# Start-up phase reworked: aggregate evacuation split between ScalarE and VectorE for sets 2 to 13, and the first convolution's input products divided between GpSimd and VectorE

A Trainium2 kernel in raw Bass, reviewed for correctness before it was run.

## The reference

~~~python
import numpy as np
import jax
import jax.numpy as jnp
def _softmax(x, axis=-1):
    return jax.nn.softmax(x, axis=axis)
def _gelu(x):
    return jax.nn.gelu(x, approximate=True)
def _silu(x):
    return jax.nn.silu(x)
def _sigmoid(x):
    return jax.nn.sigmoid(x)
def _layernorm(x, axis=-1, eps=1e-05):
    m = jnp.mean(x, axis=axis, keepdims=True)
    v = jnp.var(x, axis=axis, keepdims=True)
    return (x - m) / jnp.sqrt(v + eps)
def _scatter_add(tgt, idx, src, axis=0):
    return tgt.at[idx].add(src)
def _segment_sum(src, seg, n):
    return jax.ops.segment_sum(src, seg, n)
kernel_name = 'mk_cond_resid_d4_seqx_r2_3bbf1d'
def setup_inputs(seed: int=0):
    np.random.seed(seed)
    _w = jnp.asarray
    def _rec_inputs():
        import jax
        import jax.numpy as jnp
        _rk = jax.random.key(seed)
        x = -0.000125 + 0.9999 * jax.random.normal(jax.random.fold_in(_rk, 1), (128, 128, 2048), jnp.float32)
        _lenS = 128 - jax.random.randint(jax.random.fold_in(_rk, 7), (128,), 0, max(1, 128 // 4) + 1, jnp.int32)
        _lenS2 = 128 - jax.random.randint(jax.random.fold_in(_rk, 8), (128,), 0, max(1, 128 // 4) + 1, jnp.int32)
        cond_128 = 0.0061147 + 1.02565 * jax.random.normal(jax.random.fold_in(_rk, 11), (128, 128), jnp.float32)
        fside_S_0 = -0.022604 + 0.987366 * jax.random.normal(jax.random.fold_in(_rk, 12), (128,), jnp.float32)
        return (x, cond_128, fside_S_0)
    x, cond_128, fside_S_0 = _rec_inputs()
    def _L0_cond_setup():
        import jax, jax.numpy as jnp
        import numpy as np
        from jax import lax
        N, C_IN, L = (32, 128, 2048)
        C_OUT, K, GROUPS = (128, 9, 4)
        C_DIM, PAD, STRIDE = (128, 4, 1)
        key = jax.random.key(seed)
        k1, k2, k3, k4, k5 = jax.random.split(key, 5)
        x = jax.random.normal(k1, (N, C_IN, L), dtype=jnp.float32)
        c = jax.random.normal(k2, (N, C_DIM), dtype=jnp.float32)
        weight = jax.random.normal(k3, (C_OUT, C_IN // GROUPS, K), dtype=jnp.float32)
        c_weight = jax.random.normal(k4, (C_OUT, C_DIM), dtype=jnp.float32)
        bias = jax.random.normal(k5, (C_OUT,), dtype=jnp.float32)
        return {'x': x, 'c': c, 'weight': weight, 'c_weight': c_weight, 'bias': bias}
    _L0_cond_all = _L0_cond_setup()
    _L0_cond_in = {k: v for k, v in _L0_cond_all.items() if k in ('weight', 'c_weight')}
    del _L0_cond_all
    def _L1_cond_setup():
        import jax, jax.numpy as jnp
        import numpy as np
        K = 8
        T = 1.0
        D_EMBD = 128
        IN_C = 128
        OUT_C = 128
        BS = 32
        H = 2048
        HID = 128
        key = jax.random.key(seed)
        ks = jax.random.split(key, 10)
        s = lambda fan_in: 1.0 / np.sqrt(fan_in)
        return {'x': jax.random.normal(ks[0], (BS, IN_C, H), dtype=jnp.float32), 'embedding': jax.random.normal(ks[1], (BS, D_EMBD), dtype=jnp.float32), 'W0': jax.random.normal(ks[2], (D_EMBD, HID), dtype=jnp.float32) * s(D_EMBD), 'b0': jnp.zeros((HID,), dtype=jnp.float32), 'W1': jax.random.normal(ks[3], (HID, HID), dtype=jnp.float32) * s(HID), 'b1': jnp.zeros((HID,), dtype=jnp.float32), 'W2': jax.random.normal(ks[4], (HID, K), dtype=jnp.float32) * s(HID), 'b2': jnp.zeros((K,), dtype=jnp.float32), 'weight': jax.random.normal(ks[5], (K, OUT_C, IN_C, 1), dtype=jnp.float32) * s(IN_C), 'bias_k': jax.random.normal(ks[6], (K, OUT_C), dtype=jnp.float32) * 0.1}
    _L1_cond_all = _L1_cond_setup()
    _L1_cond_in = {k: v for k, v in _L1_cond_all.items() if k in ('W0', 'b0', 'W1', 'b1', 'W2', 'b2', 'weight', 'bias_k')}
    del _L1_cond_all
    def _L2_cond_setup():
        import jax, jax.numpy as jnp
        import numpy as np
        from jax import lax
        N, C_IN, L = (32, 128, 2048)
        C_OUT, K, GROUPS = (128, 9, 4)
        C_DIM, PAD, STRIDE = (128, 4, 1)
        key = jax.random.key(seed)
        k1, k2, k3, k4, k5 = jax.random.split(key, 5)
        x = jax.random.normal(k1, (N, C_IN, L), dtype=jnp.float32)
        c = jax.random.normal(k2, (N, C_DIM), dtype=jnp.float32)
        weight = jax.random.normal(k3, (C_OUT, C_IN // GROUPS, K), dtype=jnp.float32)
        c_weight = jax.random.normal(k4, (C_OUT, C_DIM), dtype=jnp.float32)
        bias = jax.random.normal(k5, (C_OUT,), dtype=jnp.float32)
        return {'x': x, 'c': c, 'weight': weight, 'c_weight': c_weight, 'bias': bias}
    _L2_cond_all = _L2_cond_setup()
    _L2_cond_in = {k: v for k, v in _L2_cond_all.items() if k in ('weight', 'c_weight')}
    del _L2_cond_all
    def _L3_cond_setup():
        import jax, jax.numpy as jnp
        import numpy as np
        K = 8
        T = 1.0
        D_EMBD = 128
        IN_C = 128
        OUT_C = 128
        BS = 32
        H = 2048
        HID = 128
        key = jax.random.key(seed)
        ks = jax.random.split(key, 10)
        s = lambda fan_in: 1.0 / np.sqrt(fan_in)
        return {'x': jax.random.normal(ks[0], (BS, IN_C, H), dtype=jnp.float32), 'embedding': jax.random.normal(ks[1], (BS, D_EMBD), dtype=jnp.float32), 'W0': jax.random.normal(ks[2], (D_EMBD, HID), dtype=jnp.float32) * s(D_EMBD), 'b0': jnp.zeros((HID,), dtype=jnp.float32), 'W1': jax.random.normal(ks[3], (HID, HID), dtype=jnp.float32) * s(HID), 'b1': jnp.zeros((HID,), dtype=jnp.float32), 'W2': jax.random.normal(ks[4], (HID, K), dtype=jnp.float32) * s(HID), 'b2': jnp.zeros((K,), dtype=jnp.float32), 'weight': jax.random.normal(ks[5], (K, OUT_C, IN_C, 1), dtype=jnp.float32) * s(IN_C), 'bias_k': jax.random.normal(ks[6], (K, OUT_C), dtype=jnp.float32) * 0.1}
    _L3_cond_all = _L3_cond_setup()
    _L3_cond_in = {k: v for k, v in _L3_cond_all.items() if k in ('W0', 'b0', 'W1', 'b1', 'W2', 'b2', 'weight', 'bias_k')}
    del _L3_cond_all
    return {'x': x, 'cond_128': cond_128, 'fside_S_0': fside_S_0, 'L0_cond_weight': _L0_cond_in['weight'], 'L0_cond_c_weight': _L0_cond_in['c_weight'], 'L1_cond_W0': _L1_cond_in['W0'], 'L1_cond_b0': _L1_cond_in['b0'], 'L1_cond_W1': _L1_cond_in['W1'], 'L1_cond_b1': _L1_cond_in['b1'], 'L1_cond_W2': _L1_cond_in['W2'], 'L1_cond_b2': _L1_cond_in['b2'], 'L1_cond_weight': _L1_cond_in['weight'], 'L1_cond_bias_k': _L1_cond_in['bias_k'], 'L2_cond_weight': _L2_cond_in['weight'], 'L2_cond_c_weight': _L2_cond_in['c_weight'], 'L3_cond_W0': _L3_cond_in['W0'], 'L3_cond_b0': _L3_cond_in['b0'], 'L3_cond_W1': _L3_cond_in['W1'], 'L3_cond_b1': _L3_cond_in['b1'], 'L3_cond_W2': _L3_cond_in['W2'], 'L3_cond_b2': _L3_cond_in['b2'], 'L3_cond_weight': _L3_cond_in['weight'], 'L3_cond_bias_k': _L3_cond_in['bias_k']}
def reference(x, cond_128, fside_S_0, L0_cond_weight, L0_cond_c_weight, L1_cond_W0, L1_cond_b0, L1_cond_W1, L1_cond_b1, L1_cond_W2, L1_cond_b2, L1_cond_weight, L1_cond_bias_k, L2_cond_weight, L2_cond_c_weight, L3_cond_W0, L3_cond_b0, L3_cond_W1, L3_cond_b1, L3_cond_W2, L3_cond_b2, L3_cond_weight, L3_cond_bias_k):
    import jax
    import jax.numpy as jnp
    def _L0_cond_ref(x, c, weight, c_weight, bias):
        import jax, jax.numpy as jnp
        import numpy as np
        from jax import lax
        N, C_IN, L = (32, 128, 2048)
        C_OUT, K, GROUPS = (128, 9, 4)
        C_DIM, PAD, STRIDE = (128, 4, 1)
        out = lax.conv_general_dilated(x, weight, window_strides=(STRIDE,), padding=[(PAD, PAD)], dimension_numbers=('NCH', 'OIH', 'NCH'), feature_group_count=GROUPS)
        ctx = jnp.einsum('nd,od->no', c, c_weight)
        out = out + ctx[:, :, None] + bias[None, :, None]
        return out
    def _L1_cond_ref(x, embedding, W0, b0, W1, b1, W2, b2, weight, bias_k):
        import jax, jax.numpy as jnp
        import numpy as np
        K = 8
        T = 1.0
        D_EMBD = 128
        IN_C = 128
        OUT_C = 128
        BS = 32
        H = 2048
        HID = 128
        h = jax.nn.gelu(embedding @ W0 + b0, approximate=False)
        h = jax.nn.gelu(h @ W1 + b1, approximate=False)
        att = jax.nn.softmax((h @ W2 + b2) / T, axis=-1)
        agg_w = jnp.einsum('bk,koi->boi', att, weight[..., 0])
        agg_b = att @ bias_k
        out = jnp.einsum('boi,bih->boh', agg_w, x) + agg_b[:, :, None]
        return out
    def _L2_cond_ref(x, c, weight, c_weight, bias):
        import jax, jax.numpy as jnp
        import numpy as np
        from jax import lax
        N, C_IN, L = (32, 128, 2048)
        C_OUT, K, GROUPS = (128, 9, 4)
        C_DIM, PAD, STRIDE = (128, 4, 1)
        out = lax.conv_general_dilated(x, weight, window_strides=(STRIDE,), padding=[(PAD, PAD)], dimension_numbers=('NCH', 'OIH', 'NCH'), feature_group_count=GROUPS)
        ctx = jnp.einsum('nd,od->no', c, c_weight)
        out = out + ctx[:, :, None] + bias[None, :, None]
        return out
    def _L3_cond_ref(x, embedding, W0, b0, W1, b1, W2, b2, weight, bias_k):
        import jax, jax.numpy as jnp
        import numpy as np
        K = 8
        T = 1.0
        D_EMBD = 128
        IN_C = 128
        OUT_C = 128
        BS = 32
        H = 2048
        HID = 128
        h = jax.nn.gelu(embedding @ W0 + b0, approximate=False)
        h = jax.nn.gelu(h @ W1 + b1, approximate=False)
        att = jax.nn.softmax((h @ W2 + b2) / T, axis=-1)
        agg_w = jnp.einsum('bk,koi->boi', att, weight[..., 0])
        agg_b = att @ bias_k
        out = jnp.einsum('boi,bih->boh', agg_w, x) + agg_b[:, :, None]
        return out
    x = x + _L0_cond_ref(x, cond_128, L0_cond_weight, L0_cond_c_weight, fside_S_0)
    x = x + _L1_cond_ref(x, cond_128, L1_cond_W0, L1_cond_b0, L1_cond_W1, L1_cond_b1, L1_cond_W2, L1_cond_b2, L1_cond_weight, L1_cond_bias_k)
    x = x + _L2_cond_ref(x, cond_128, L2_cond_weight, L2_cond_c_weight, fside_S_0)
    x = x + _L3_cond_ref(x, cond_128, L3_cond_W0, L3_cond_b0, L3_cond_W1, L3_cond_b1, L3_cond_W2, L3_cond_b2, L3_cond_weight, L3_cond_bias_k)
    return x
_drawn_inputs = setup_inputs
def setup_inputs(seed=0):
    import zlib
    import numpy as np
    out = dict(_drawn_inputs(seed))
    spreads = {'L1_cond_b0': (0.0, 0.611),
     'L1_cond_b1': (0.0, 0.436),
     'L1_cond_b2': (0.0, 0.346),
     'L3_cond_b0': (0.0, 0.53),
     'L3_cond_b1': (0.0, 0.357),
     'L3_cond_b2': (0.0, 0.275)}
    factors = {'L1_cond_bias_k': 35.953, 'L3_cond_bias_k': 64.0}
    for name, (base, spread) in spreads.items():
        noise = np.random.default_rng([zlib.crc32(name.encode()), seed]).standard_normal(out[name].shape)
        drawn = base * np.exp(spread * noise) if base else spread * noise
        out[name] = jnp.asarray(drawn.astype(out[name].dtype))
    for name, factor in factors.items():
        out[name] = (out[name] * factor).astype(out[name].dtype)
    return out
~~~

## The kernel before

This version passed the check below.

Parts that the change does not touch are left out, as marked.

~~~python
from contextlib import ExitStack
import concourse.bass as bass
from concourse import mybir
F32 = mybir.dt.float32
ALU = mybir.AluOpType
ACT = mybir.ActivationFunctionType
AX = mybir.AxisListType
P = 128
GROUPS = 4
CG = P // GROUPS
PH = 4
PAR = 2
BLOCK = PH * PAR
BANK = 512
PB = 2
PRODUCTS = 4
SPREAD = 4
WARMING = 8
EYE_ROW = 1
ONLY_EVEN, BOTH, SIGNED, ONLY_ODD = range(PRODUCTS)
PROD_ORDER = (BOTH, SIGNED, ONLY_EVEN, ONLY_ODD)
A, B_HALF = 0, 1
LOWER, UPPER = slice(0, P // 2), slice(P // 2, P)
LEADING, TRAILING = (0, 1), (2, 3)
CONV_SIGNALS = 8
COPIES = 3
def conditioned_layers(nc, x, wide, bias_k, b2, experts, expert_rows, conv_w, out):
    B, C, L = x.shape
    PAIRS = B // PB
    EXPERTS = bias_k.shape[0]
    R = L // BLOCK
    ROW = R + 1
    XROW = L + BLOCK
    T = PB * ROW
    HALF = PH * T + 1
    SLICE = P * P // PH
    SETS = SLICE // BANK
    LEAD = 2
    assert C == P and B == P and PB * R == BANK and PAR * R == BANK and PAIRS > 4
    mix_dram = [nc.dram_tensor(f"mix_dram{m}", (B, P * P), F32).ap() for m in range(2)]
    with ExitStack() as ctx:
        def sb(name, shape, dtype=F32):
            return ctx.enter_context(nc.sbuf_tensor(name, shape, dtype))
        def sem(name):
            return ctx.enter_context(nc.semaphore(name))
# ... lines 46 to 64 left out
        psum = ctx.enter_context(nc.psum_tensor("psum", [P, 2, 4, BANK], F32))
# ... lines 66 to 77 left out
        AHEAD = 14
        home_of = list(range(10)) + [0, 1, 4, 5, 10, 11]
        LAST_IN_SHARED, LAST_IN_Y, LAST_IN_DIFF = ((6, 7), (10, 11)), ((2, 3), (12, 13)), (8, 9)
        ATT_BANK = ((A, 0), (A, 1))
# ... lines 82 to 95 left out
        x2_clear = sem("x2_clear")
        edges_clear = sem("edges_clear")
        rows_loaded = [sem(f"rows_loaded{m}") for m in range(2)]
        experts_loaded = [sem(f"experts_loaded{m}") for m in range(2)]
# ... lines 100 to 104 left out
        mlp_act = sem("mlp_act")
        max_ready = sem("max_ready")
        att_ready = sem("att_ready")
        att_t_ready = sem("att_t_ready")
        ctx_pe = sem("ctx_pe")
        beta_ready = sem("beta_ready")
        through_pe = sem("through_pe")
        blended = sem("blended")
        bias_pe = sem("bias_pe")
        bias_ready = sem("bias_ready")
        agg_pe = sem("agg_pe")
        agg_taken = {"act": sem("agg_taken_act"), "dve": sem("agg_taken_dve")}
        agg_stored = [sem(f"agg_stored{j}") for j in range(2 * SETS)]
        picked = sem("picked")
        x_loaded = sem("x_loaded")
        diff_ready = [sem(f"diff_ready{v}") for v in range(2)]
        conv_done = [sem(f"conv_done{v}") for v in range(2)]
        shared_ready = [sem(f"shared_ready{v}") for v in range(2)]
        sums_taken = [sem(f"sums_taken{v}") for v in range(2)]
        y_ready = [sem(f"y_ready{v}") for v in range(2)]
        mix_loaded = [sem(f"mix_loaded{m}") for m in range(2)]
        mix_done = [sem(f"mix_done{m}") for m in range(2)]
        x2_ready = sem("x2_ready")
        x2_upper = sem("x2_upper")
        out_upper = sem("out_upper")
        agg_part = sem("agg_part")
        sums_part = sem("sums_part")
        y_part = sem("y_part")
        out_ready = sem("out_ready")
        out_stored = [sem(f"out_stored{b}") for b in range(PB)]
        SMALL_LOADS = 16 * 2
        MIX_LOADS = 16 * PH
        def half_of(j):
            return A if j == 1 else j % 2
        HALVED = (2, 3, 4, 5, 6)
        def taken(j):
            return agg_taken["act"], j + 1
        def upper_taken(j):
            return agg_taken["dve"], HALVED.index(j) + 1
        def same_home_before(j):
            return max(k for k in range(j) if home_of[k] == home_of[j])
        def load_x_on(queue, n):
            for b in range(PB):
                queue.dma_start(xin[:, b * XROW + PH:b * XROW + PH + L], x[PB * n + b]).then_inc(x_loaded, 16)
        def load_mix_on(queue, m, n, home=None):
            home = m if home is None else home
            src = mix_dram[m].rearrange("b (g i o) -> i b g o", g=GROUPS, i=CG)
            for r in range(PH):
                queue.dma_start(mixw[home][CG * r:CG * (r + 1)], src[:, bass.ds(PB * n, PB)]
                                ).then_inc(mix_loaded[home], 16)
# ... lines 155 to 163 left out
        def has_front(i):
            return not (whole(i) and i >= PAIRS)
        def has_middle(i):
            return not (whole(i) and not 1 <= i <= PAIRS)
        def has_back(i):
            return not (whole(i) and i < 2)
        def has_next(i):
            return not (whole(i) and i + 1 >= PAIRS)
        def diff_of(v, kind):
            if v == 0:
                return diff0[:, PROD_ORDER.index(kind)]
            return {BOTH: diff2[:, 0], SIGNED: diff2[:, 1], ONLY_EVEN: diff0[:, 0], ONLY_ODD: diff0[:, 1]}[kind]
        def x2_of(b, phases):
            into = x2[:].rearrange("p (j c) -> p j c", j=PAR)[:, :, 0:PH * T]
            into = into.rearrange("p j (r b m) -> p j r b m", r=PH, b=PB)[:, :, phases, b, 0:R]
            return into, psum[:, b, :, :].rearrange("p r (j m) -> p j r m", j=PAR)[:, :, phases]
        def out_of(b, phases):
            return (outb[:, b, :].rearrange("p (m j r) -> p m j r", j=PAR, r=PH)[:, :, :, phases],
# ... lines 182 to 184 left out
        def _(sp):
            def load_taps(v):
                for d, into in enumerate((prod_w[v][:, ONLY_EVEN], centre_taps[v], prod_w[v][:, ONLY_ODD])):
                    sp.dma_start(into, conv_w[v][:, d]).then_inc(taps_loaded[v], 16)
            def load_rows(m):
                sp.wait_ge(rows_clear[m], 1)
                for at, given in ((slice(0, P, SPREAD), slice(0, P // SPREAD)),
                                  (slice(EYE_ROW, P, CG), slice(P // SPREAD, P // SPREAD + PH))):
                    into = rows[m][at, :].rearrange("q (n c) -> q n c", n=SETS)
                    sp.dma_start(into, expert_rows[m][:, given].rearrange("n q c -> q n c")
                                 ).then_inc(rows_loaded[m], 16)
            def columns_of(m, j):
# ... lines 197 to 202 left out
            def store_agg(j):
                m, part = divmod(j, SETS)
                sp.wait_ge(*taken(j))
                if j in HALVED:
                    sp.wait_ge(*upper_taken(j))
                if j == AHEAD:
                    sp.wait_ge(agg_part, 1)
                sp.dma_start(columns_of(m, part), homes[home_of[j]]).then_inc(agg_stored[j], 16)
            for j in range(SETS):
                store_agg(j)
            load_taps(1)
            sp.wait_ge(taps_ready, 1)
            for j in range(SETS):
                sp.wait_ge(agg_stored[j], 16)
            load_mix_on(sp, 0, 0)
            sp.wait_ge(diff_ready[0], PRODUCTS)
            load_x_on(sp, 1)
            for j in range(SETS, AHEAD):
                store_agg(j)
            def step(i):
                if whole(i) and i == 0:
                    for j in range(AHEAD, 2 * SETS):
                        store_agg(j)
                if whole(i) and i == 1:
                    for j in range(SETS, 2 * SETS):
                        sp.wait_ge(agg_stored[j], 16)
                    sp.wait_ge(taps_ready, 2)
                    load_mix_on(sp, 1, 0)
                if whole(i) and i == PAIRS:
                    sp.wait_ge(mix_done[0], PB * PAIRS)
                    load_mix_on(sp, 1, PAIRS - 1, home=0)
                if has_back(i):
# ... lines 235 to 242 left out
                    if has_front(i):
                        sp.wait_ge(mix_done[1], PB * (i - 1))
                        load_mix_on(sp, 1, i - 1)
                if not (whole(i) and i + 2 >= PAIRS):
                    sp.wait_ge(diff_ready[0], PRODUCTS * (i + 2))
                    load_x_on(sp, i + 2)
                if has_next(i):
# ... lines 250 to 253 left out
                sp.wait_ge(out_stored[b], 16 * (PAIRS + b))
        @block.gpsimd
        def _(pool):
            pool.memset(rows[1], 0.0).then_inc(rows_clear[1], 1)
            for b in range(PB):
                pool.memset(xin[:, b * XROW:b * XROW + PH], 0.0)
                e = pool.memset(xin[:, b * XROW + PH + L:(b + 1) * XROW], 0.0)
            e.then_inc(edges_clear, 1)
            pool.memset(x2[:], 0.0).then_inc(x2_clear, 1)
            pool.wait_ge(par_loaded, 16)
            step = [0]
            def done(ins):
                step[0] += 1
                ins.then_inc(taps_step, 1)
                pool.wait_ge(taps_step, step[0])
            for v in range(2):
                middle = centre_taps[v]
                w = prod_w[v]
                pool.wait_ge(taps_loaded[v], 16 * 3)
                if v == 1:
                    pool.wait_ge(diff_ready[0], PRODUCTS)
                for s in range(PH):
                    centre = middle[:, s, CG * s:CG * (s + 1)]
                    pool.tensor_tensor(centre, centre, small_eye, ALU.add)
                done(pool.tensor_tensor(w[:, SIGNED], w[:, ONLY_EVEN], w[:, ONLY_ODD], ALU.add))
                pool.tensor_scalar(middle, middle, 0.5, None, ALU.mult)
                done(pool.tensor_scalar(w[:, SIGNED], w[:, SIGNED], 0.5, None, ALU.mult))
                done(pool.tensor_tensor(w[:, BOTH], w[:, SIGNED], middle, ALU.add))
                pool.tensor_tensor(w[:, SIGNED], middle, w[:, SIGNED], ALU.subtract).then_inc(taps_ready, 1)
        @block.tensor
        def _(pe):
            pe.wait_ge(blank, 1)
            for _ in range(WARMING):
                pe.matmul(psum[:, B_HALF, 3, 0:B], hid[0]["att_t"][:], hid[0]["att_t"][:], start=True, stop=True)
            pe.wait_ge(par_loaded, 16)
            pe.wait_ge(filled, 1)
            for m in range(2):
                pe.matmul(psum[:, A, m, 0:B], par[m]["w0"], emb_sb, start=True, stop=True).then_inc(mlp_pe, 1)
            for v in range(2):
                pe.matmul(psum[:, A, 2 + v, 0:B], ctx_sb[v], emb_sb, start=True, stop=True).then_inc(ctx_pe, 1)
            for m in range(2):
                pe.wait_ge(mlp_act, 1 + m)
                pe.matmul(psum[:, A, m, 0:B], par[m]["w1"], hid[m]["h"][:], start=True, stop=True).then_inc(mlp_pe, 1)
            pe.wait_ge(small_loaded, SMALL_LOADS)
            for m in range(2):
# ... lines 299 to 318 left out
            def finish_bias(m):
                pe.wait_ge(blended, m + 1)
                into = psum[:, B_HALF, 2 * m, 0:B]
                pe.matmul(into, hid[m]["h"][:], eye_sb, start=True, stop=False)
                pe.matmul(into, eye_sb, hid[m]["beta"][:], start=False, stop=False)
                pe.matmul(into, bias_k_sb[:, m, :], hid[m]["att_t"][0:CG, :], start=False, stop=True
                          ).then_inc(bias_pe, 1)
            def aggregate(m, j, half):
# ... lines 327 to 334 left out
            bias_through_experts(1)
            pe.wait_ge(*taken(0))
            aggregate(0, 1, half_of(1))
            finish_bias(0)
            finish_bias(1)
            pe.wait_ge(*taken(1))
            aggregate(0, 2, half_of(2))
            pe.wait_ge(bias_ready, 2)
            aggregate(0, 3, half_of(3))
            for j in range(4, AHEAD):
                if j == SETS:
                    pe.wait_ge(rows_loaded[1], 16 * 2)
                pe.wait_ge(*taken(j - 2))
                if j - 2 in HALVED:
                    pe.wait_ge(*upper_taken(j - 2))
                aggregate(j // SETS, j % SETS, half_of(j))
            def nothing():
                pass
            def conv_tile(v, kind, half, s, g, cols, start=False, stop=False):
                at = slice(CG * g, CG * (g + 1))
                moving = diff_of(v, kind).rearrange("p (s b m) -> p s b m", s=PH, b=PB)[at, s, :, 0:R]
                return pe.matmul(psum[cols, half, g, :], prod_w[v][at, kind, s, cols], moving,
                                 start=start, stop=stop, skip_group_check=True)
            def wide_set(v, kind, half, s, groups, start=False, stop=False):
                for g in groups:
                    for cols in (LOWER, UPPER):
                        mm = conv_tile(v, kind, half, s, g, cols, start, stop)
                return mm
            def divided_set(v, s, groups, halves):
                for g in groups:
                    mm = conv_tile(v, ONLY_EVEN, halves[0], s, g, LOWER, stop=s == 1)
                    other = conv_tile(v, ONLY_ODD, halves[1], s + 2, g, UPPER)
                return mm
            def conv(v, n, a_free, b_free, diffs, late, halves=(A, B_HALF), second=nothing, odd=None):
                A, B_HALF = halves
                sem_a, count_a = a_free
                pe.wait_ge(taps_ready, v + 1)
                pe.wait_ge(diff_ready[v], diffs[0])
                pe.wait_ge(sem_a, count_a)
                wide_set(v, BOTH, A, 0, LEADING, start=True)
                late()
                wide_set(v, BOTH, A, 1, LEADING)
                wide_set(v, BOTH, A, 0, TRAILING, start=True)
                second()
                wide_set(v, BOTH, A, 2, LEADING)
                wide_set(v, BOTH, A, 1, TRAILING)
                wide_set(v, BOTH, A, 3, LEADING).then_inc(conv_done[v], 1)
                wide_set(v, BOTH, A, 2, TRAILING)
                sem_b, count_b = b_free
                pe.wait_ge(diff_ready[v], diffs[1])
                pe.wait_ge(sem_b, count_b)
                wide_set(v, SIGNED, B_HALF, 0, LEADING, start=True)
                wide_set(v, BOTH, A, 3, TRAILING).then_inc(conv_done[v], 1)
                for s in range(1, PH):
                    mm = wide_set(v, SIGNED, B_HALF, s, LEADING)
                    if s == PH - 1:
                        mm.then_inc(conv_done[v], 1)
                    wide_set(v, SIGNED, B_HALF, s - 1, TRAILING, start=s == 1)
                pe.wait_ge(diff_ready[v], diffs[2])
                pe.wait_ge(shared_ready[v], COPIES * n + 1)
                wide_set(v, ONLY_EVEN, A, 3, LEADING)
                wide_set(v, SIGNED, B_HALF, 3, TRAILING).then_inc(conv_done[v], 1)
                wide_set(v, ONLY_EVEN, A, 2, LEADING)
                wide_set(v, ONLY_EVEN, A, 3, TRAILING)
                pe.wait_ge(shared_ready[v], COPIES * n + 2)
                if odd is not None:
                    pe.wait_ge(diff_ready[v], odd)
                divided_set(v, 0, LEADING, halves)
                wide_set(v, ONLY_EVEN, A, 2, TRAILING)
                divided_set(v, 1, LEADING, halves).then_inc(conv_done[v], 1)
                pe.wait_ge(shared_ready[v], COPIES * n + 3)
                divided_set(v, 0, TRAILING, halves)
                wide_set(v, ONLY_ODD, B_HALF, 0, LEADING)
                divided_set(v, 1, TRAILING, halves).then_inc(conv_done[v], 1)
                wide_set(v, ONLY_ODD, B_HALF, 1, LEADING, stop=True).then_inc(conv_done[v], 1)
                wide_set(v, ONLY_ODD, B_HALF, 0, TRAILING)
            def conv_tail(v, half=B_HALF):
                wide_set(v, ONLY_ODD, half, 1, TRAILING, stop=True).then_inc(conv_done[v], 1)
            def mix_set(m, half, b, g, rows_at, home=None):
                home = m if home is None else home
                for r in rows_at:
                    at = slice(CG * r, CG * (r + 1))
                    for cols in (LOWER, UPPER):
                        mm = pe.matmul(psum[cols, half, r, :], mixw[home][at, b, g, cols], y[home][at, :, g, b, :],
                                       start=g == 0, stop=g == GROUPS - 1)
                return mm
            def mix(m, n, a_free, a_free_trailing, b_free, late, parts=False):
                if parts:
                    pe.wait_ge(y_part, 2)
                else:
                    pe.wait_ge(y_ready[m], 2 * n + 2)
                pe.wait_ge(mix_loaded[m], MIX_LOADS * (n + 1))
                pe.wait_ge(*a_free)
                mix_set(m, A, 0, 0, LEADING)
                late()
                mix_set(m, A, 0, 1, LEADING)
                pe.wait_ge(*a_free_trailing)
# ... lines 432 to 434 left out
                for g in range(2, GROUPS):
                    mix_set(m, A, 0, g, LEADING)
                    mix_set(m, A, 0, g - 1, TRAILING)
                pe.wait_ge(*b_free)
                mix_set(m, B_HALF, 1, 0, LEADING)
                mix_set(m, A, 0, GROUPS - 1, TRAILING).then_inc(mix_done[m], 1)
                for g in range(1, GROUPS):
                    mix_set(m, B_HALF, 1, g, LEADING)
                    mix_set(m, B_HALF, 1, g - 1, TRAILING)
            def half_mix(b, home, late, second=nothing):
                mix_set(1, b, b, 0, LEADING, home)
                late()
                mix_set(1, b, b, 1, LEADING, home)
                second()
                mix_set(1, b, b, 0, TRAILING, home)
                for g in range(2, GROUPS):
                    mix_set(1, b, b, g, LEADING, home)
                    mix_set(1, b, b, g - 1, TRAILING, home)
            def half_mix_tail(b, home):
                mix_set(1, b, b, GROUPS - 1, TRAILING, home).then_inc(mix_done[1], 1)
            def mix_tail(m):
                mix_set(m, B_HALF, 1, GROUPS - 1, TRAILING).then_inc(mix_done[m], 1)
            def front(i):
                if whole(i) and i == 0:
                    conv(0, 0, taken(AHEAD - 2), taken(AHEAD - 1), (1, 2, 4), nothing)
                else:
                    conv(0, i, (x2_ready, PB * (i - 1) + 1), (x2_ready, PB * (i - 1) + 2),
                         (PRODUCTS * i + (1 if whole(i) and i == 1 else 3),
                          PRODUCTS * i + (2 if whole(i) and i == 1 else 4),
                          PRODUCTS * i + (3 if whole(i) and i == 1 else 4)), lambda: mix_tail(0),
                         odd=PRODUCTS * i + 4 if whole(i) and i == 1 else None)
            def last(i):
                n = i - 2
                if has_front(i):
                    mix(1, n, (sums_taken[0], COPIES * i + 1), (sums_taken[0], COPIES * i + 2),
                        (sums_taken[0], COPIES * i + 3), lambda: conv_tail(0))
            def last_two():
                n = PAIRS - 1
                pe.wait_ge(y_ready[1], 2 * n)
                pe.wait_ge(mix_loaded[1], MIX_LOADS * n)
                pe.wait_ge(x2_ready, PB * PAIRS - 1)
                half_mix(0, 1, lambda: mix_tail(0))
                pe.wait_ge(x2_upper, 1)
                conv(1, n, (x2_ready, PB * PAIRS), (out_ready, PB * (n - 1) + 1),
                     (PRODUCTS * n + 1, PRODUCTS * n + 3, PRODUCTS * n + 4), lambda: half_mix_tail(0, 1),
                     halves=(B_HALF, A), odd=PRODUCTS * n + 5, second=lambda: pe.wait_ge(diff_ready[1], PRODUCTS * n + 2))
                pe.wait_ge(sums_taken[1], COPIES * n + 1)
                half_mix(1, 1, lambda: conv_tail(1, A), lambda: pe.wait_ge(sums_taken[1], COPIES * n + 2))
                pe.wait_ge(y_ready[1], 2 * n + 3)
                pe.wait_ge(mix_loaded[0], MIX_LOADS * (PAIRS + 1))
                half_mix(0, 0, lambda: half_mix_tail(1, 1), lambda: pe.wait_ge(y_ready[1], 2 * n + 4))
                pe.wait_ge(out_ready, PB * n)
                half_mix(1, 0, lambda: half_mix_tail(0, 0))
                half_mix_tail(1, 0)
            def middle(i):
                n = i - 1
                diffs = (PRODUCTS * n + 1, PRODUCTS * n + 2, PRODUCTS * n + 4)
                if has_back(i):
                    conv(1, n, (out_ready, PB * (i - 2) + 1), (out_ready, PB * (i - 2) + 2), diffs,
                         lambda: mix_tail(1))
                else:
                    conv(1, n, (sums_taken[0], COPIES * i + 2), (sums_taken[0], COPIES * i + 3), diffs,
                         lambda: conv_tail(0))
            def first_mix(i):
                if whole(i) and i == 0:
                    mix(0, 0, (agg_part, 1), taken(AHEAD), taken(AHEAD + 1), nothing, parts=True)
                else:
                    mix(0, i, (sums_taken[1], COPIES * (i - 1) + 1), (sums_taken[1], COPIES * (i - 1) + 2),
                        (sums_taken[1], COPIES * (i - 1) + 3), lambda: conv_tail(1))
            def step(i):
                if has_front(i):
                    front(i)
                if whole(i) and i == 0:
                    conv_tail(0)
                    for j in range(AHEAD, 2 * SETS):
                        pe.wait_ge(sums_taken[0], 2 + j - AHEAD)
                        aggregate(j // SETS, j % SETS, half_of(j))
                if whole(i) and i >= PAIRS:
# ... lines 513 to 523 left out
        def _(act):
# ... lines 525 to 554 left out
            def take_sums(v, n, halves=(A, B_HALF), home=None):
                A, B_HALF = halves
# ... lines 557 to 574 left out
                act.wait_ge(conv_done[v], done + 5)
                nc.scalar.copy(into[:, 0, 0:2], psum[:, A, 0:2, :]).then_inc(sums_taken[v], 1)
                act.wait_ge(conv_done[v], done + 6)
                nc.scalar.copy(into[:, 0, 2:4], psum[:, A, 2:4, :]).then_inc(sums_taken[v], 1)
                if whole(n) and v == 1 and n == PAIRS - 1:
                    act.wait_ge(conv_done[v], done + 7)
                    nc.scalar.copy(into[:, 1, 0:2], psum[:, B_HALF, 0:2, :]).then_inc(sums_taken[v], 1)
                    act.wait_ge(conv_done[v], done + 8)
                    nc.scalar.copy(into[:, 1, 2:4], psum[:, B_HALF, 2:4, :]).then_inc(sums_taken[v], 1)
                    return
                if whole(n) and v == 0 and n == 0:
                    act.wait_ge(conv_done[v], 7)
                    nc.scalar.copy(into[:, 1, 0:2], psum[:, B_HALF, 0:2, :]).then_inc(sums_part, 1)
                    act.wait_ge(conv_done[v], 8)
                    nc.scalar.copy(into[:, 1, 2:4], psum[:, B_HALF, 2:4, :]).then_inc(sums_taken[v], 1)
                    return
                act.wait_ge(conv_done[v], done + 8)
                nc.scalar.copy(into[:, 1], psum[:, B_HALF, :, :]).then_inc(sums_taken[v], 1)
            def give_out(i, b, phases=slice(0, PH)):
                n = i - 2
# ... lines 595 to 598 left out
            def step(i):
# ... lines 600 to 611 left out
                if whole(i) and i == 0:
                    for j in range(AHEAD, 2 * SETS):
                        take_agg(j)
                if whole(i) and i >= PAIRS:
                    give_out(i, 0)
                    if i == PAIRS:
                        take_sums(1, PAIRS - 1, halves=(B_HALF, A), home=0)
                        give_out(i, 1)
                    else:
                        give_out(i, 1, phases=slice(0, PH // 2))
                        act.wait_ge(out_ready, PB * PAIRS)
# ... lines 623 to 630 left out
                if has_front(i):
                    if whole(i) and i == 0:
                        act.wait_ge(x2_clear, 1)
                    for b in range(PB):
                        act.wait_ge(mix_done[0], PB * i + b + 1)
                        phases = slice(0, PH // 2 if whole(i) and i == PAIRS - 1 and b == 1 else PH)
                        nc.scalar.activation(*x2_of(b, phases), ACT.Identity, bias=bias_now[:, 2 * PB + b, 0:1]
                                             ).then_inc(x2_ready, 1)
            pipeline(act, step)
        @block.vector
        def _(dve):
            chain = [0]
            def link(ins):
                chain[0] += 1
                ins.then_inc(dve_step, 1)
                dve.wait_ge(dve_step, chain[0])
            def diff_of_xin(n, kinds):
                dve.wait_ge(x_loaded, 16 * PB * (n + 1))
                eighths = xin[:].rearrange("p (m c) -> p c m", c=BLOCK)
                at = [eighths[:, PH * (q % 2):PH * (q % 2 + 1), q // 2:q // 2 + T - 1] for q in range(4)]
                make_diffs(0, at, kinds, lambda kind: diff_of(0, kind).rearrange(
                    "p (s c) -> p s c", s=PH)[:, :, 0:T - 1])
            def diff_of_x2(n, kinds):
                dve.wait_ge(x2_ready, PB * (n + 1))
                if whole(n) and n == 0:
                    for j in LAST_IN_DIFF:
                        dve.wait_ge(agg_stored[j], 16)
                size = PH * T - 1
                at = [x2[:, start:start + size] for start in (HALF - 1, 0, HALF, 1)]
                make_diffs(1, at, kinds, lambda kind: diff_of(1, kind)[:, 0:size])
            def make_diffs(v, at, kinds, into):
                for kind in kinds:
                    in0, in1, op = {ONLY_EVEN: (at[0], at[2], ALU.subtract), BOTH: (at[1], at[2], ALU.add),
                                    SIGNED: (at[2], at[1], ALU.subtract), ONLY_ODD: (at[3], at[1], ALU.subtract)}[kind]
                    nc.vector.tensor_tensor(into(kind), in0, in1, op).then_inc(diff_ready[v], 1)
            nc.vector.memset(hid[0]["att_t"][:], 0.0).then_inc(blank, 1)
            nc.vector.memset(ones[:], 1.0)
            nc.vector.memset(bias_k_sb[:], 0.0).then_inc(filled, 1)
            nc.vector.memset(rows[0], 0.0).then_inc(rows_clear[0], 1)
            for m in range(2):
                link(nc.vector.memset(hid[m]["att"][:], 0.0))
                link(nc.vector.memset(hid[m]["att"][:, 0, EYE_ROW:EYE_ROW + 1], 1.0))
            nc.vector.memset(bias_table[:, 0:LEAD * PB, :], 0.0)
            link(nc.vector.memset(bias_table[:, LEAD * PB + B:, :], 0.0))
            dve.wait_ge(par_loaded, 16)
            for v in range(2):
                dve.wait_ge(ctx_pe, v + 1)
                nc.vector.tensor_scalar(hid[v]["beta"][:], psum[:, A, 2 + v, 0:B], fside_sb, None, ALU.add
                                        ).then_inc(beta_ready, 1)
            for m in range(2):
# ... lines 681 to 683 left out
            for m in range(2):
                h = hid[m]
                dve.wait_ge(mlp_act, 5 + m)
                link(nc.vector.reciprocal(h["inv"][:], h["sum"][:]))
                nc.vector.tensor_scalar(h["att"][:, :, 0], h["exp"][:], h["inv"][:], None, ALU.mult).then_inc(att_ready, 1)
            for m in range(2):
                dve.wait_ge(mlp_pe, 7 + m)
                half, bank = ATT_BANK[m]
                nc.vector.tensor_copy(hid[m]["att_t"][:], psum[:, half, bank, 0:B]).then_inc(att_t_ready, 1)
            for m in range(2):
                dve.wait_ge(through_pe, m + 1)
                link(nc.vector.tensor_tensor(
                    weighted[m], psum[:, B_HALF, 2 * m:2 * m + 2, :].rearrange("p n (k o) -> p (n k) o", o=P),
                    hid[m]["att"][:, :, 0:1].to_broadcast([P, EXPERTS, P]), ALU.mult))
                nc.vector.tensor_reduce(hid[m]["h"][:], weighted[m].rearrange("p k o -> p o k"), AX.X, ALU.add
                                        ).then_inc(blended, 1)
            for m in range(2):
                dve.wait_ge(bias_pe, m + 1)
                nc.vector.tensor_copy(bias_table[:, LEAD * PB:LEAD * PB + B, m], psum[:, B_HALF, 2 * m, 0:B]
                                      ).then_inc(bias_ready, 1)
            for j in HALVED:
                dve.wait_ge(agg_pe, j + 1)
                nc.vector.tensor_copy(homes[home_of[j]][:, PH // 2:PH], psum[:, half_of(j), PH // 2:PH, :]
                                      ).then_inc(agg_taken["dve"], 1)
            dve.wait_ge(edges_clear, 1)
            diff_of_xin(0, (BOTH, SIGNED, ONLY_EVEN, ONLY_ODD))
            def outputs(v, n, home=None):
                home = v if home is None else home
                flat = y[home][:].rearrange("p j g b m -> p j (g b m)")
                kept = shared[v][:].rearrange("p j g c -> p j (g c)")
                dve.wait_ge(shared_ready[v], COPIES * n + 3)
                if whole(n) and v == 0 and n == 0:
                    lead, trail = slice(0, GROUPS // 2 * BANK), slice(GROUPS // 2 * BANK, GROUPS * BANK)
                    dve.wait_ge(sums_taken[v], 1)
                    nc.vector.tensor_tensor(flat[:, 0, lead], flat[:, 0, lead], kept[:, 1, lead], ALU.subtract
                                            ).then_inc(y_part, 1)
                    dve.wait_ge(sums_taken[v], 2)
                    nc.vector.tensor_tensor(flat[:, 0, trail], flat[:, 0, trail], kept[:, 1, trail], ALU.subtract
                                            ).then_inc(y_ready[v], 1)
                    dve.wait_ge(sums_part, 1)
                    nc.vector.tensor_tensor(flat[:, 1, lead], flat[:, 1, lead], kept[:, 0, lead], ALU.add
                                            ).then_inc(y_part, 1)
                    dve.wait_ge(sums_taken[v], 3)
                    nc.vector.tensor_tensor(flat[:, 1, trail], flat[:, 1, trail], kept[:, 0, trail], ALU.add
                                            ).then_inc(y_ready[v], 1)
                    return
                if whole(n) and v == 1 and n == PAIRS - 1:
                    mid = GROUPS // 2 * BANK
                    dve.wait_ge(sums_taken[v], COPIES * n + 1)
                    nc.vector.tensor_tensor(flat[:, 0, 0:mid], flat[:, 0, 0:mid], kept[:, 1, 0:mid], ALU.subtract
                                            ).then_inc(y_ready[v], 1)
                    dve.wait_ge(sums_taken[v], COPIES * n + 2)
                    nc.vector.tensor_tensor(flat[:, 0, mid:], flat[:, 0, mid:], kept[:, 1, mid:], ALU.subtract
                                            ).then_inc(y_ready[v], 1)
                    dve.wait_ge(sums_taken[v], COPIES * n + 3)
                    nc.vector.tensor_tensor(flat[:, 1, 0:mid], flat[:, 1, 0:mid], kept[:, 0, 0:mid], ALU.add
                                            ).then_inc(y_ready[v], 1)
                    dve.wait_ge(sums_taken[v], COPIES * n + 4)
                    nc.vector.tensor_tensor(flat[:, 1, mid:], flat[:, 1, mid:], kept[:, 0, mid:], ALU.add
                                            ).then_inc(y_ready[v], 1)
                    return
                dve.wait_ge(sums_taken[v], COPIES * n + 2)
                nc.vector.tensor_tensor(flat[:, 0], flat[:, 0], kept[:, 1], ALU.subtract).then_inc(y_ready[v], 1)
                dve.wait_ge(sums_taken[v], COPIES * n + 3)
                nc.vector.tensor_tensor(flat[:, 1], flat[:, 1], kept[:, 0], ALU.add).then_inc(y_ready[v], 1)
            def last_diffs():
                n = PAIRS - 1
# ... lines 751 to 756 left out
                for at in (slice(0, mid), slice(mid, size)):
                    if at.start:
                        dve.wait_ge(x2_upper, 1)
                    nc.vector.tensor_tensor(diff_of(1, BOTH)[:, at], x2[:, at], x2[:, HALF + at.start:HALF + at.stop],
                                            ALU.add).then_inc(diff_ready[1], 1)
                diff_of_x2(n, (SIGNED, ONLY_EVEN, ONLY_ODD))
            def last_out():
# ... lines 764 to 798 left out
def kernel(x, cond_128, fside_S_0, L0_cond_weight, L0_cond_c_weight, L1_cond_W0, L1_cond_b0, L1_cond_W1, L1_cond_b1,
# ... lines 800 to 806 left out
    def give(name, a):
        a = np.ascontiguousarray(a)
        arrays[name] = a
        return nc.dram_tensor(name, a.shape, mybir.dt.from_np(a.dtype), kind="ExternalInput").ap()
# ... lines 811 to 839 left out
    args = {
# ... lines 841 to 849 left out
        "out": nc.dram_tensor("out", x.shape, F32, kind="ExternalOutput").ap(),
# ... lines 851 to 855 left out
~~~

## The change

The start-up is meant to shorten by halving more of the early PSUM evacuations. ScalarE takes banks 0 and 1 of each aggregate set and VectorE takes banks 2 and 3, now for sets 2 to 13 instead of 2 to 6. VectorE therefore reaches the first pair's input products later, so GpSimd builds `BOTH` and `SIGNED` around its tap preparation and signals them on a new semaphore, `first_diffs`. VectorE keeps `ONLY_EVEN` and `ONLY_ODD`, and the first convolution and the next x load wait for both producers.

~~~diff
--- before.py
+++ after.py
@@ -116,8 +116,9 @@
         agg_taken = {"act": sem("agg_taken_act"), "dve": sem("agg_taken_dve")}
         agg_stored = [sem(f"agg_stored{j}") for j in range(2 * SETS)]
         picked = sem("picked")
         x_loaded = sem("x_loaded")
+        first_diffs = sem("first_diffs")
         diff_ready = [sem(f"diff_ready{v}") for v in range(2)]
         conv_done = [sem(f"conv_done{v}") for v in range(2)]
         shared_ready = [sem(f"shared_ready{v}") for v in range(2)]
         sums_taken = [sem(f"sums_taken{v}") for v in range(2)]
@@ -135,9 +136,9 @@
         SMALL_LOADS = 16 * 2
         MIX_LOADS = 16 * PH
         def half_of(j):
             return A if j == 1 else j % 2
-        HALVED = (2, 3, 4, 5, 6)
+        HALVED = tuple(range(2, AHEAD))
         def taken(j):
             return agg_taken["act"], j + 1
         def upper_taken(j):
             return agg_taken["dve"], HALVED.index(j) + 1
@@ -214,8 +215,9 @@
             sp.wait_ge(taps_ready, 1)
             for j in range(SETS):
                 sp.wait_ge(agg_stored[j], 16)
             load_mix_on(sp, 0, 0)
+            sp.wait_ge(first_diffs, 2)
             sp.wait_ge(diff_ready[0], PRODUCTS)
             load_x_on(sp, 1)
             for j in range(SETS, AHEAD):
                 store_agg(j)
@@ -265,11 +267,19 @@
             def done(ins):
                 step[0] += 1
                 ins.then_inc(taps_step, 1)
                 pool.wait_ge(taps_step, step[0])
+            def first_diff(kind, op):
+                eighths = xin[:].rearrange("p (m c) -> p c m", c=BLOCK)
+                pool.tensor_tensor(diff_of(0, kind).rearrange("p (s c) -> p s c", s=PH)[:, :, 0:T - 1],
+                                   eighths[:, 0:PH, 1:T], eighths[:, PH:, 0:T - 1], op).then_inc(first_diffs, 1)
             for v in range(2):
                 middle = centre_taps[v]
                 w = prod_w[v]
+                if v == 0:
+                    pool.wait_ge(x_loaded, 16 * PB)
+                    pool.wait_ge(edges_clear, 1)
+                    first_diff(BOTH, ALU.add)
                 pool.wait_ge(taps_loaded[v], 16 * 3)
                 if v == 1:
                     pool.wait_ge(diff_ready[0], PRODUCTS)
                 for s in range(PH):
@@ -279,8 +289,10 @@
                 pool.tensor_scalar(middle, middle, 0.5, None, ALU.mult)
                 done(pool.tensor_scalar(w[:, SIGNED], w[:, SIGNED], 0.5, None, ALU.mult))
                 done(pool.tensor_tensor(w[:, BOTH], w[:, SIGNED], middle, ALU.add))
                 pool.tensor_tensor(w[:, SIGNED], middle, w[:, SIGNED], ALU.subtract).then_inc(taps_ready, 1)
+                if v == 0:
+                    first_diff(SIGNED, ALU.subtract)
         @block.tensor
         def _(pe):
             pe.wait_ge(blank, 1)
             for _ in range(WARMING):
@@ -364,13 +376,13 @@
                 for g in groups:
                     mm = conv_tile(v, ONLY_EVEN, halves[0], s, g, LOWER, stop=s == 1)
                     other = conv_tile(v, ONLY_ODD, halves[1], s + 2, g, UPPER)
                 return mm
-            def conv(v, n, a_free, b_free, diffs, late, halves=(A, B_HALF), second=nothing, odd=None):
+            def conv(v, n, a_free, b_free, diffs, late, halves=(A, B_HALF), second=nothing, odd=None, made=None):
                 A, B_HALF = halves
                 sem_a, count_a = a_free
                 pe.wait_ge(taps_ready, v + 1)
-                pe.wait_ge(diff_ready[v], diffs[0])
+                pe.wait_ge(diff_ready[v] if made is None else made, diffs[0])
                 pe.wait_ge(sem_a, count_a)
                 wide_set(v, BOTH, A, 0, LEADING, start=True)
                 late()
                 wide_set(v, BOTH, A, 1, LEADING)
@@ -380,10 +392,12 @@
                 wide_set(v, BOTH, A, 1, TRAILING)
                 wide_set(v, BOTH, A, 3, LEADING).then_inc(conv_done[v], 1)
                 wide_set(v, BOTH, A, 2, TRAILING)
                 sem_b, count_b = b_free
-                pe.wait_ge(diff_ready[v], diffs[1])
+                pe.wait_ge(diff_ready[v] if made is None else made, diffs[1])
                 pe.wait_ge(sem_b, count_b)
+                if made is not None:
+                    pe.wait_ge(*upper_taken(AHEAD - 1))
                 wide_set(v, SIGNED, B_HALF, 0, LEADING, start=True)
                 wide_set(v, BOTH, A, 3, TRAILING).then_inc(conv_done[v], 1)
                 for s in range(1, PH):
                     mm = wide_set(v, SIGNED, B_HALF, s, LEADING)
@@ -455,9 +469,10 @@
             def mix_tail(m):
                 mix_set(m, B_HALF, 1, GROUPS - 1, TRAILING).then_inc(mix_done[m], 1)
             def front(i):
                 if whole(i) and i == 0:
-                    conv(0, 0, taken(AHEAD - 2), taken(AHEAD - 1), (1, 2, 4), nothing)
+                    pe.wait_ge(*upper_taken(AHEAD - 2))
+                    conv(0, 0, taken(AHEAD - 2), taken(AHEAD - 1), (1, 2, PRODUCTS), nothing, made=first_diffs)
                 else:
                     conv(0, i, (x2_ready, PB * (i - 1) + 1), (x2_ready, PB * (i - 1) + 2),
                          (PRODUCTS * i + (1 if whole(i) and i == 1 else 3),
                           PRODUCTS * i + (2 if whole(i) and i == 1 else 4),
@@ -647,23 +662,24 @@
             def diff_of_xin(n, kinds):
                 dve.wait_ge(x_loaded, 16 * PB * (n + 1))
                 eighths = xin[:].rearrange("p (m c) -> p c m", c=BLOCK)
                 at = [eighths[:, PH * (q % 2):PH * (q % 2 + 1), q // 2:q // 2 + T - 1] for q in range(4)]
-                make_diffs(0, at, kinds, lambda kind: diff_of(0, kind).rearrange(
+                make_diffs(0, n, at, kinds, lambda kind: diff_of(0, kind).rearrange(
                     "p (s c) -> p s c", s=PH)[:, :, 0:T - 1])
             def diff_of_x2(n, kinds):
                 dve.wait_ge(x2_ready, PB * (n + 1))
                 if whole(n) and n == 0:
                     for j in LAST_IN_DIFF:
                         dve.wait_ge(agg_stored[j], 16)
                 size = PH * T - 1
                 at = [x2[:, start:start + size] for start in (HALF - 1, 0, HALF, 1)]
-                make_diffs(1, at, kinds, lambda kind: diff_of(1, kind)[:, 0:size])
-            def make_diffs(v, at, kinds, into):
+                make_diffs(1, n, at, kinds, lambda kind: diff_of(1, kind)[:, 0:size])
+            def make_diffs(v, n, at, kinds, into):
                 for kind in kinds:
                     in0, in1, op = {ONLY_EVEN: (at[0], at[2], ALU.subtract), BOTH: (at[1], at[2], ALU.add),
                                     SIGNED: (at[2], at[1], ALU.subtract), ONLY_ODD: (at[3], at[1], ALU.subtract)}[kind]
-                    nc.vector.tensor_tensor(into(kind), in0, in1, op).then_inc(diff_ready[v], 1)
+                    nc.vector.tensor_tensor(into(kind), in0, in1, op).then_inc(diff_ready[v], PRODUCTS // len(kinds)
+                                                                               if whole(n) and (v, n) == (0, 0) else 1)
             nc.vector.memset(hid[0]["att_t"][:], 0.0).then_inc(blank, 1)
             nc.vector.memset(ones[:], 1.0)
             nc.vector.memset(bias_k_sb[:], 0.0).then_inc(filled, 1)
             nc.vector.memset(rows[0], 0.0).then_inc(rows_clear[0], 1)
@@ -705,9 +721,9 @@
                 dve.wait_ge(agg_pe, j + 1)
                 nc.vector.tensor_copy(homes[home_of[j]][:, PH // 2:PH], psum[:, half_of(j), PH // 2:PH, :]
                                       ).then_inc(agg_taken["dve"], 1)
             dve.wait_ge(edges_clear, 1)
-            diff_of_xin(0, (BOTH, SIGNED, ONLY_EVEN, ONLY_ODD))
+            diff_of_xin(0, (ONLY_EVEN, ONLY_ODD))
             def outputs(v, n, home=None):
                 home = v if home is None else home
                 flat = y[home][:].rearrange("p j g b m -> p j (g b m)")
                 kept = shared[v][:].rearrange("p j g c -> p j (g c)")
~~~

## The check

The check is the build for the chip, then a run in the instruction-level simulator with its race detector on. The run must end, and the outputs must be finite and agree with the reference within bounds. The ways it can end:

A. it passes
B. a data race: two accesses to the same memory (SBUF, PSUM or DRAM) that nothing orders, a PSUM bank conflict among them
C. a semaphore race: a wait that different increments can meet, or an increment or clear that is not ordered with a wait and can change what the wait sees
D. deadlock or hang: instructions wait on each other for ever, whether the build finds the cycle, the simulator stops, or the run times out
E. NaN or inf turns up in an output or on the way
F. wrong values: finite, but they differ from the reference by more than the check allows
G. a read of memory that was never written or still holds another tile's data, or an access out of bounds
H. the build refuses the kernel: no space, an operand or instruction that the hardware rules do not allow, or a check of the builder such as low-precision accumulation
I. the chip stops the program with an error

## The review, before the run

**Least trusted: VectorE's copies into reused homes.** `HALVED = tuple(range(2, AHEAD))` now covers j = 2..13. VectorE's loop is unchanged: `dve.wait_ge(agg_pe, j + 1)`, then a copy into `homes[home_of[j]][:, PH // 2:PH]`. With `home_of = list(range(10)) + [0, 1, 4, 5, 10, 11]`, sets 2..9 each go into a home used for the first time. Sets 10, 11, 12 and 13 go back into homes 0, 1, 4 and 5.

Those homes are the sources of earlier stores: `sp.dma_start(columns_of(m, part), homes[home_of[j]]).then_inc(agg_stored[j], 16)`. A writer of set 10 must therefore wait for `agg_stored[0]` to reach 16. Sets 11, 12 and 13 need `agg_stored[1]`, `[4]` and `[5]`. The helper `same_home_before` exists for this. Its use is out of sight, most likely in ScalarE's `take_agg`, and VectorE has no such wait.

An indirect order could still save it, so the chain for j = 10 matters:
- `agg_pe` >= 11 comes from PE's `aggregate` of set 10.
- PE waited there for `taken(8)` and `upper_taken(8)`.
- Set 8 goes to a fresh home, so neither ScalarE nor VectorE needs a finished store before copying it.
- `rows_loaded[1]` is an input load and implies no store.

So nothing visible carries `agg_stored[0]` to VectorE. For j = 11 the chain ends at set 9, also a fresh home. For j = 12, `taken(10)` can carry ScalarE's wait for store 0, but home 4 needs store 4. For j = 13, `taken(11)` can carry store 1, but home 5 needs store 5.

ScalarE's own wait for set 10 protects only banks 0 and 1 of the home. VectorE writes the upper half independently and may run ahead of ScalarE. By the Trainium skill's DMA page, only the full completion count shows that a transfer is over, so having issued the store orders nothing. The old range stopped at 6, before any reuse, so the loop was safe then.

**PSUM hand-over: safe.** The lower and upper halves are different banks. PE waits `upper_taken(j - 2)` before reusing a half. Before `conv(0, 0)` it waits `upper_taken(12)` = 11 and `taken(12)` for half A. Before the first SIGNED set it waits `taken(13)` and `upper_taken(13)` = 12 for half B. Twelve VectorE increments exist.

**Product counts: safe.** `first_diffs` receives 1 + 1, and conv waits for 1 and then 2. VectorE's two products add `PRODUCTS // 2` = 2 each, so `diff_ready[0]` is 4 after pair 0. Later trips add four ones, so their `PRODUCTS * i + k` thresholds still hold. An increment of 2 on a compute instruction is a small build doubt.

**xin: safe.** GpSimd waits `x_loaded` 32 and `edges_clear`. The next load waits for `first_diffs` 2 and `diff_ready[0]` 4, so it cannot overwrite pair 0 or satisfy the first wait.

**Product arithmetic: safe.** `BOTH` is at[1] + at[2] and `SIGNED` is at[2] − at[1]. GpSimd's operands `eighths[:, 0:PH, 1:T]` and `eighths[:, PH:, 0:T - 1]` are exactly those two views.

**diff0 overlays: open.** GpSimd now writes `BOTH` much earlier. Whether `weighted` or another temporary lives there is in omitted lines. A clash would also be a race.

**Deadlock: none found.** SP stores sets 0..7 before it waits for the products. VectorE needs sets up to 13, which need only stores 0, 1, 4 and 5 on ScalarE's side. GpSimd's SIGNED product needs only taps 0 and x.

**Numerics and reads of unwritten memory.** Columns and dtypes are as before, and GpSimd touches no PSUM. The stores were probably finished in time by the clock, so the likely symptom is a detector report rather than wrong numbers.

Chances: A 10%, B 79%, C 2%, D 2%, E 1%, F 2%, G 1%, H 3%, I 0%.

Forecast: B

## The result

The version failed with a data race.

~~~text
RaceCondition: Single-core race (core 0)
WRITE(shared1) without proper synchronization with prior op READ(shared1) that updates agg_stored0 to 16, but this WRITE only waited on agg_stored0 >= 0. The prior op is SDMA packets on HWDGE queue of SP (qSPDynamicHW) engines 0,1,2,3,4,5,6,7,8,9,10,11,12,13,14,15 (#9 on engine 0).
Prior Instruction I-65 :  SP DMACopy wait:S[agg_taken_act]>=1 out=[dt.float32@mix_dram0_set:[[4096, 512], [1, 1], [1, 512]]] in=[dt.float32@shared1_set:[[4096, 128], [512, 4], [1, 512]]] queue=qSPDynamicHW mode=Copy oob_is_err=True cce_op=AluOpType.bypass single_packet=False ant_dge_precooked=False  update:S[agg_stored0]+=16
Current Instruction I-2838 : DVE TensorCopy wait:S[agg_pe]>=11 out=[dt.float32@shared1_set+1024:[[4096, 128], [1, 1024]]] in=[dt.float32@psum_set+1024:[[4096, 128], [1, 1024]]]  update:S[agg_taken_dve]++1
~~~

## The repair

A later version passed the same check. Against the failing version:

~~~diff
--- before.py
+++ after.py
@@ -713,18 +713,20 @@
                     hid[m]["att"][:, :, 0:1].to_broadcast([P, EXPERTS, P]), ALU.mult))
                 nc.vector.tensor_reduce(hid[m]["h"][:], weighted[m].rearrange("p k o -> p o k"), AX.X, ALU.add
                                         ).then_inc(blended, 1)
             for m in range(2):
                 dve.wait_ge(bias_pe, m + 1)
                 nc.vector.tensor_copy(bias_table[:, LEAD * PB:LEAD * PB + B, m], psum[:, B_HALF, 2 * m, 0:B]
                                       ).then_inc(bias_ready, 1)
             for j in HALVED:
                 dve.wait_ge(agg_pe, j + 1)
+                if j >= 10:
+                    dve.wait_ge(agg_stored[same_home_before(j)], 16)
                 nc.vector.tensor_copy(homes[home_of[j]][:, PH // 2:PH], psum[:, half_of(j), PH // 2:PH, :]
                                       ).then_inc(agg_taken["dve"], 1)
             dve.wait_ge(edges_clear, 1)
             diff_of_xin(0, (ONLY_EVEN, ONLY_ODD))
             def outputs(v, n, home=None):
                 home = v if home is None else home
                 flat = y[home][:].rearrange("p j g b m -> p j (g b m)")
                 kept = shared[v][:].rearrange("p j g c -> p j (g c)")
                 dve.wait_ge(shared_ready[v], COPIES * n + 3)
~~~

## Why

**Fault.** The change widens `HALVED` from `(2, 3, 4, 5, 6)` to `tuple(range(2, AHEAD))`, with `AHEAD = 14`. VectorE's loop still waits only with `dve.wait_ge(agg_pe, j + 1)` before it copies into `homes[home_of[j]][:, PH // 2:PH]`. That wait says that PE has finished set j in PSUM. It does not carry the completion of the earlier store that read the reused home into which set j goes.

In `home_of`, entries 0 to 9 are all different. Entries 10, 11, 12 and 13 are homes 0, 1, 4 and 5 again. The old range stopped at 6, so every VectorE copy went to a home used for the first time. In the new range four copies go to homes that earlier stores read.

**How the message arises.**
- `wait:S[agg_pe]>=11` is `j + 1` with j = 10. The source `psum_set+1024` is half A, bank 2, which fits `half_of(10)` = 0 and `PH // 2` = 2.
- The prior instruction waits for `agg_taken_act` >= 1, which is `taken(0)`. It updates `agg_stored0`, so it is the store of set 0 into `mix_dram0`.
- Set 0's store reads four runs of 512 floats per partition from offset 0 of `shared1`, elements 0 to 2047. VectorE writes 1024 floats from offset 1024, elements 1024 to 2047. Its whole write lies inside the range that the store reads.

SP issues set 0's store after ScalarE has taken set 0. The store signals its end only through `agg_stored[0]`. Before set 10, PE waits for `taken(8)` and `upper_taken(8)`. Set 8 has a home of its own, so nothing in the printed code makes those increments depend on the store of set 0. VectorE has not waited on `agg_stored[0]` by then, hence "only waited on agg_stored0 >= 0".

In the version before, VectorE did not copy set 10 at all, and that version passed the check. A wait that ScalarE makes before its own half of a set does not hold back VectorE's half of that set, which is a separate instruction on a separate engine. ScalarE's code for this is left out.

**Repair.** Both added lines matter: `if j >= 10:` and `dve.wait_ge(agg_stored[same_home_before(j)], 16)`. The helper gives 0, 1, 4 and 5 for j = 10, 11, 12 and 13. Each `agg_stored` semaphore belongs to one store and receives 16 once, so `>= 16` means that store has finished. This puts the reading DMA before the overwriting copy, so it cures the fault rather than silencing the report. The `j >= 10` guard is needed because a home used for the first time has no earlier set, and the helper's `max` would be taken over nothing.

The waits close no cycle. SP issues the stores of sets 0 to 7 before it waits for `taps_ready`, and the repaired version ran to the end.

The diff contains nothing else. `first_diffs`, the GpSimd products, the increments of 2 on `diff_ready[0]` and the added PE waits all stay as they were, and the check passed with them. They are not part of this fault.

**Not settled.** Only the first report is shown, for set 10. Sets 11, 12 and 13 have the same missing wait in the printed code, but no message names them. The message also does not show whether the copy really overlapped the transfer in simulated time, or whether any value came out wrong.

## On a chip

It could do harm: if set 0's store were still reading when VectorE copied set 10, `mix_dram0` could receive some of set 10's values in the part of set 0 that came from banks 2 and 3, with no error from the code. The Trainium skill's page "DMA: Bandwidth & Descriptors" says that only the full completion count shows that a transfer is over. PE's work on sets 1 to 10 lies between the signal that lets the store start and the copy, so the overlap may be rare, and no chip run is shown.

## The review in hindsight

The review named the fault and its letter. The deciding step was to expand `home_of` over the widened `HALVED` and see that "Sets 10, 11, 12 and 13 go back into homes 0, 1, 4 and 5". It then asked which semaphore would tell VectorE that the earlier store had ended.

It also looked for an indirect order before concluding. It followed `agg_pe` >= 11 back through `taken(8)` and `upper_taken(8)` to a home used for the first time, and found that nothing visible carried `agg_stored[0]`. The report names that pair: set 0's store and the copy of set 10.

The "diff0 overlays: open" point did not turn into a fault: the repaired version keeps the GpSimd products unchanged and passes.

## What to carry to other kernels

When a loop's range is widened, expand its index table over the new range and look for every slot that repeats. The old body may have needed no reuse wait only because it never reached one. When one engine's copy is split between two engines, check for each of them what orders its write after the earlier DMA that reads the destination: a wait of its own, or a chain of waits that carries that DMA's completion to it. A wait for the producer in PSUM does not protect the SBUF buffer from an earlier DMA that reads it unless it carries that DMA's completion, and here it is the store's full count of 16, not its issue, that says its read is over.
